# A change to a kernel

A Trainium2 kernel in raw Bass. Each change is traced through the code before it is run; then its result is given, and at the end why.

## The inputs

The reference program's inputs, by name, type and shape:

~~~text
x: float32 [8, 256, 1024]
itok_B_0_2: int32 [8]
condB_thresholds: float32 [8]
condB_deltas: float32 [8]
condB_zeropoints: float32 [8]
itok_B_3_7: int32 [8]
L0_cond_W: float32 [1024, 1024]
L0_cond_lora_A: float32 [5, 1024, 32]
L0_cond_lora_B_w: float32 [1024, 32]
L2_cond_weight: float32 [8, 1024, 1024]
L3_cond_A: float32 [8, 1024, 16]
L3_cond_B: float32 [8, 16, 1024]
~~~

## The kernel

This version passes the check below. Parts that the changes do not touch are left out, as marked.

~~~python
from contextlib import ExitStack
import concourse.bass as bass
import numpy as np
from concourse import mybir
ALU = mybir.AluOpType
ACT = mybir.ActivationFunctionType
F32 = mybir.dt.float32
F32R = mybir.dt.float32r
F8 = mybir.dt.float8e5
I8 = mybir.dt.int8
I32 = mybir.dt.int32
P = 128
B, S, D = 8, 256, 1024
T = D // P
BW = T * S
HW = BW // 2
CW = BW // 4
HALF = T // 2
QUAD = 32
R0 = 32
R3 = 16
G = 8
TOP_LEVEL = 63.0
# ... lines 24 to 34 stand in the diff
            return ctx.enter_context(nc.sbuf_tensor(name, shape, dt))
        def ps(name, shape):
            return ctx.enter_context(nc.psum_tensor(name, shape, F32))
        def sem(name):
# ... lines 39 to 48 stand in the diff
        cand = sb("cand", [P, CANDS, BW], F32)
        mask = sb("mask", [P, MASKS, BW], F8)
        x3 = sb("x3", [P, BW], F32)
        a0_raw = sb("a0_raw", [P, T, R0], F32)
        a0_split = sb("a0_split", [P, T, 4, R0], F32R)
        b0_split = sb("b0_split", [P, D], F32R)
        low_split = sb("low_split", [P, S], F32R)
        b3_raw = sb("b3_raw", [P, T, R3], F32)
        b3_wide = sb("b3_wide", [P, T, 4, QUAD], F32)
        a3_raw = sb("a3_raw", [P, D], F32)
        a3_split = sb("a3_split", [P, D], F32R)
        bx_split = sb("bx_split", [P, S], F32R)
        ident = sb("ident", [P, P], F32)
        table_warmup = sb("table_warmup", [P, 1], F32)
        thr = sb("thr", [P, G], F32)
        delta = sb("delta", [P, G], F32)
        zp = sb("zp", [P, G], F32)
        sorted_thr = sb("sorted_thr", [P, G], F32)
        thr_bias = sb("thr_bias", [P, G], F32)
        inv_delta = sb("inv_delta", [P, G], F32)
        top = sb("top", [P, G], F32)
        lower = sb("lower", [P, G], F32)
        upper = sb("upper", [P, G], F32)
        label_ids = sb("label_ids", [1, B], I32)
        adapter_ids = sb("adapter_ids", [1, B], I32)
        l0_ps = ps("l0_ps", [P, 2, HW])
        l2_ps = ps("l2_ps", [P, 2, CW])
        l3_ps = ps("l3_ps", [P, CW])
        bx_ps = ps("bx_ps", [P, CW])
        ids_loaded = sem("ids_loaded")
        params_loaded = sem("params_loaded")
        b0_loaded = sem("b0_loaded")
        w0_loaded = [sem(f"w0_loaded{o}") for o in range(T)]
        x_loaded = [sem(f"x_loaded{h}") for h in range(2)]
        a0_loaded = sem("a0_loaded")
        w2_loaded = [sem(f"w2_loaded{q}") for q in range(4)]
        b3_loaded = sem("b3_loaded")
        a3_loaded = sem("a3_loaded")
        out_stored = [sem(f"out_stored{q}") for q in range(4)]
        ident_zeroed = sem("ident_zeroed")
        ident_ready = sem("ident_ready")
        gaps_zeroed = sem("gaps_zeroed")
        param_step = sem("param_step")
        diag_added = sem("diag_added")
        w0_hi_done = sem("w0_hi_done")
        w0_split_done = sem("w0_split_done")
        b0_hi_done = sem("b0_hi_done")
        b0_split_done = sem("b0_split_done")
        x_hi_done = sem("x_hi_done")
        x_split_done = sem("x_split_done")
        a0_hi_done = sem("a0_hi_done")
        a0_split_done = sem("a0_split_done")
# ... lines 101 to 107 stand in the diff
        rounded = sem("rounded")
        masked = sem("masked")
        scaled = sem("scaled")
        clipped = sem("clipped")
        merged = sem("merged")
        x2_done = sem("x2_done")
        l2_done = sem("l2_done")
        x3_done = sem("x3_done")
        b3_done = sem("b3_done")
        a3_hi_done = sem("a3_hi_done")
        a3_split_done = sem("a3_split_done")
        bx_done = sem("bx_done")
        bx_hi_done = sem("bx_hi_done")
        bx_split_done = sem("bx_split_done")
        l3_done = sem("l3_done")
        out_done = sem("out_done")
        def units_of(b):
            return [u for u, unit in enumerate(UNITS) if unit[0] == b]
        def x2_count(b):
            return units_of(b)[-1] + 1
        def x2_unit(u):
            b, first, n = UNITS[u]
            return x2[:, b % SLOTS, first:first + n]
        def l2_bank(b, q):
# ... lines 132 to 139 stand in the diff
            def load_x(b):
                for h in range(2):
                    cols = slice(h * HW, (h + 1) * HW)
                    sp.dma_start(x_raw[:, cols], x[b, :, cols]).then_inc(x_loaded[h], 16)
            def load_a0(b):
# ... lines 145 to 161 stand in the diff
                else:
                    sp.wait_ge(b3_done, b)
                    sp.wait_ge(a3_split_done, b)
                sp.dma_start(b3_raw[:, :, :].rearrange("p k r -> p (k r)"),
                             b3[bass.ds(adapter, 1)].rearrange("l p w -> p (l w)")).then_inc(b3_loaded, 16)
                for q in range(4):
                    sp.dma_start(a3_raw[q * QUAD:q * QUAD + R3, :],
                                 a3[bass.ds(adapter, 1)].rearrange("l r w -> r (l w)")).then_inc(a3_loaded, 16)
            def load_batch(b):
                sp.wait_ge(x_split_done, 2 * b)
                load_x(b)
                sp.wait_ge(a0_split_done, b)
                load_a0(b)
            def store(b, q):
                sp.wait_ge(out_done, b * 4 + q + 1)
                sp.dma_start(out[b, q], x3[:, q * CW:(q + 1) * CW]).then_inc(out_stored[q], 16)
            sp.dma_start(x_raw[:, 0:HW], x[0, :, 0:HW]).then_inc(x_loaded[0], 16)
            load_w0(0)
# ... lines 180 to 213 stand in the diff
                sp.wait_ge(out_stored[q], 16 * B)
        @block.gpsimd
        def _(pool):
            pool.memset(ident[:, :], 0.0).then_inc(ident_zeroed, 1)
            pool.wait_ge(ident_zeroed, 1)
            pool.affine_select(out=ident[:, :], in_=ident[:, :], compare_op=ALU.not_equal, fill=1.0,
                               base=0, pattern=[[-1, P]], channel_multiplier=1).then_inc(ident_ready, 1)
            pool.memset(b3_wide[:, :, :, :], 0.0).then_inc(gaps_zeroed, 1)
            pool.wait_ge(b0_split_done, 1)
            pool.memset(a3_raw[:, :], 0.0).then_inc(gaps_zeroed, 1)
            pool.wait_ge(gaps_zeroed, 2)
            for b in range(B):
                pool.wait_ge(b3_loaded, (b + 1) * 16)
                if b > 0:
                    pool.wait_ge(bx_done, b)
                pool.tensor_copy(b3_wide[:, :, :, 0:R3],
                                 b3_raw[:, :, :].unsqueeze(2).to_broadcast([P, T, 4, R3])).then_inc(b3_done, 1)
                pool.wait_ge(b3_done, b + 1)
        @block.scalar
        def _(act):
# ... lines 234 to 249 stand in the diff
                    act.wait_ge(low_done, b)
                act.activation(a0_split[:, :, :, :], a0_raw[:, :, :].unsqueeze(2).to_broadcast([P, T, 4, R0]),
                               ACT.Copy).then_inc(a0_hi_done, 1)
            def split_batch(b):
                split_x(b, 0)
                split_x(b, 1)
                split_a0(b)
            def low_rank_hi(b):
                act.wait_ge(low_done, b + 1)
                if b > 0:
                    act.wait_ge(l0_done, 2 * b)
                act.activation(low_split[:, :], bx_ps[:, 0:S], ACT.Copy).then_inc(low_hi_done, 1)
            def drain_l0(b, h):
                act.wait_ge(l0_done, 2 * b + h + 1)
                if b >= SLOTS:
                    act.wait_ge(x3_done, 4 * (b - SLOTS) + 4)
                act.activation(x2[:, b % SLOTS, h * HW:(h + 1) * HW], l0_ps[:, h, :], ACT.Copy).then_inc(x0_done, 1)
            def split_a3(b):
                act.wait_ge(a3_loaded, (b + 1) * 64)
                if b > 0:
                    act.wait_ge(l3_done, 4 * b)
                act.activation(a3_split[:, :], a3_raw[:, :], ACT.Copy).then_inc(a3_hi_done, 1)
            def split_bx(b):
                act.wait_ge(bx_done, b + 1)
                if b > 0:
                    act.wait_ge(l3_done, 4 * b)
# ... lines 276 to 282 stand in the diff
                act.activation(magnitude[:, 0:n], x2_unit(u), ACT.Abs).then_inc(mag_done, 1)
            def candidate(u, j):
                b, first, n = UNITS[u]
# ... lines 286 to 292 stand in the diff
                               scale=inv_delta[:, k:k + 1]).then_inc(rounded, 1)
            def test(u, j):
                n = UNITS[u][2]
                m = u * (G - 1) + j - 1
                k = G - 1 - j
                if m >= MASKS:
                    before, i = divmod(m - MASKS, G - 1)
                    act.wait_ge(merged, before * G + i + 2)
                act.activation(mask[:, m % MASKS, 0:n], magnitude[:, 0:n], ACT.Relu, bias=thr_bias[:, k:k + 1],
# ... lines 302 to 358 stand in the diff
                candidate(u, 1)
                act.wait_ge(mag_done, u + 1)
                for j in range(1, G):
                    test(u, j)
                    if j + 1 < G:
                        candidate(u, j + 1)
                    between(u, j)
            act.wait_ge(ident_ready, 1)
            act.activation(table_warmup[:, :], ident[:, 0:1], ACT.Abs)
            split_x(0, 0)
            split_w0(0)
            split_x(0, 1)
            split_a0(0)
            split_w0(1)
            act.wait_ge(b0_loaded, 4 * 16)
            act.activation(b0_split[:, :], a3_raw[:, :], ACT.Copy, scale=0.5).then_inc(b0_hi_done, 1)
            low_rank_hi(0)
            for n in range(2, T):
                split_w0(n)
            drain_l0(0, 0)
# ... lines 379 to 401 stand in the diff
                dve.tensor_tensor(a0_split[:, :, 2, :], a0_raw[:, :, :], a0_split[:, :, 2, :].bitcast(F32),
                                  ALU.subtract).then_inc(a0_split_done, 1)
            def split_batch(b):
                split_x(b, 0)
                split_x(b, 1)
                split_a0(b)
            def low_rank_lo(b):
                rows = slice(3 * QUAD, 4 * QUAD)
                dve.wait_ge(low_hi_done, b + 1)
                dve.tensor_tensor(low_split[rows, :], bx_ps[rows, 0:S], low_split[rows, :].bitcast(F32),
                                  ALU.subtract).then_inc(low_split_done, 1)
            def split_a3(b):
                rows = slice(2 * QUAD, 4 * QUAD)
                dve.wait_ge(a3_hi_done, b + 1)
                dve.tensor_tensor(a3_split[rows, :], a3_raw[rows, :], a3_split[rows, :].bitcast(F32),
                                  ALU.subtract).then_inc(a3_split_done, 1)
            def split_bx(b):
                dve.wait_ge(bx_hi_done, b + 1)
                for q in (1, 3):
                    rows = slice(q * QUAD, (q + 1) * QUAD)
                    dve.tensor_tensor(bx_split[rows, :], bx_ps[rows, 0:S], bx_split[rows, :].bitcast(F32),
                                      ALU.subtract).then_inc(bx_split_done, 1)
            def drain_l2(b, q):
                cols = slice(q * CW, (q + 1) * CW)
                if b > 0:
                    dve.wait_ge(out_stored[q], 16 * b)
                dve.wait_ge(l2_done, b * 4 + q + 1)
                dve.tensor_tensor(x3[:, cols], l2_bank(b, q), x2[:, b % SLOTS, cols], ALU.add).then_inc(x3_done, 1)
# ... lines 430 to 436 stand in the diff
                k = G - 1 - j
                t = cand[:, c % CANDS, 0:n]
                dve.wait_ge(rounded, c + 1)
                dve.tensor_scalar(t, t, -ROUND, delta[:, k:k + 1], ALU.add, ALU.mult).then_inc(scaled, 1)
            def clip(u, j):
                n = UNITS[u][2]
                c = u * G + j
                k = G - 1 - j
                t = cand[:, c % CANDS, 0:n]
                dve.wait_ge(scaled, c + 1)
                dve.tensor_scalar(t, t, lower[:, k:k + 1], upper[:, k:k + 1], ALU.max, ALU.min).then_inc(clipped, 1)
            def merge(u, j):
                n = UNITS[u][2]
                c = u * G + j
                y = quant[:, 0:n]
                t = cand[:, c % CANDS, 0:n]
                dve.wait_ge(clipped, c + 1)
                if j == 0:
                    dve.wait_ge(mag_done, u + 1)
                    if u > 0:
                        dve.wait_ge(x2_done, u)
                    dve.scalar_tensor_tensor(y, magnitude[:, 0:n], sorted_thr[:, G - 1:G], t, ALU.is_gt, ALU.mult)\
                        .then_inc(merged, 1)
                else:
                    m = u * (G - 1) + j - 1
                    dve.wait_ge(masked, m + 1)
                    dve.wait_ge(merged, c)
# ... lines 464 to 523 stand in the diff
                        split_bx(s - 1)
# ... lines 525 to 548 stand in the diff
                for j in range(G):
                    if j + 1 < G:
                        scale(u, j + 1)
                    merge(u, j)
                    if j + 1 < G:
                        clip(u, j + 1)
                    between(u, j)
                dve.wait_ge(merged, (u + 1) * G)
                dve.tensor_tensor(x2_unit(u), x2_unit(u), quant[:, 0:UNITS[u][2]], ALU.add).then_inc(x2_done, 1)
            dve.wait_ge(ident_ready, 1)
            add_diag(0)
            split_x(0, 0)
            split_w0(0)
            split_x(0, 1)
            add_diag(1)
            split_a0(0)
            split_w0(1)
            add_diag(2)
            rows = slice(QUAD, 2 * QUAD)
            dve.wait_ge(b0_hi_done, 1)
            dve.scalar_tensor_tensor(b0_split[rows, :], a3_raw[rows, :], 0.5,
                                     b0_split[rows, :].bitcast(F32), ALU.mult, ALU.subtract).then_inc(b0_split_done, 1)
            low_rank_lo(0)
            for n in range(2, T):
                if n + 1 < T:
                    add_diag(n + 1)
                split_w0(n)
            dve.wait_ge(params_loaded, 3 * 16)
            dve.max(sorted_thr[:, :], thr[:, :]).then_inc(param_step, 1)
            dve.reciprocal(inv_delta[:, :], delta[:, :]).then_inc(param_step, 1)
            dve.tensor_scalar(top[:, :], zp[:, :], -1.0, TOP_LEVEL, ALU.mult, ALU.add).then_inc(param_step, 1)
            dve.scalar_tensor_tensor(lower[:, :], zp[:, :], -1.0, delta[:, :], ALU.mult, ALU.mult)\
                .then_inc(param_step, 1)
            dve.wait_ge(param_step, 3)
            dve.tensor_tensor(upper[:, :], top[:, :], delta[:, :], ALU.mult).then_inc(param_step, 1)
            dve.tensor_scalar(thr_bias[:, :], sorted_thr[:, :], -STEEP, None, ALU.mult).then_inc(param_step, 1)
            dve.wait_ge(param_step, 6)
            for u in range(len(UNITS)):
# ... lines 587 to 592 stand in the diff
                finish(b, q)
        @block.tensor
        def _(pe):
            def main0(b, o):
                h = o // HALF
                dst = l0_ps[:, h, (o % HALF) * S:(o % HALF + 1) * S]
                if o == h * HALF and b > 0:
                    pe.wait_ge(x0_done, 2 * (b - 1) + h + 1)
                if b == 0:
                    pe.wait_ge(w0_hi_done, ORDER.index(o) + 1)
                for half in range(2):
                    if o == 0:
                        pe.wait_ge(x_split_done, 2 * b + half + 1)
                    for w, v in ((w0_hi, x_hi), (w0_hi, x_lo), (w0_lo, x_hi)):
# ... lines 607 to 616 stand in the diff
                if o == 0:
                    pe.wait_ge(low_split_done, b + 1)
                    if b == 0:
                        pe.wait_ge(b0_split_done, 1)
                last = nc.tensor.matmul(dst, b0_split[:, o * P:(o + 1) * P], low_split[:, :], start=False, stop=True)
                if o in (HALF - 1, T - 1):
                    last.then_inc(l0_done, 1)
            def low_rank0(b, after):
                pe.wait_ge(x_split_done, 2 * b + 2)
                pe.wait_ge(a0_split_done, b + 1)
                if after > 0:
                    pe.wait_ge(bx_split_done, 2 * after)
# ... lines 629 to 652 stand in the diff
                if q == 0:
                    pe.wait_ge(x2_done, x2_count(b))
                    if b > 0:
                        pe.wait_ge(out_done, 4 * b - 1)
                else:
                    if q > 1:
                        pe.wait_ge(x3_done, b * 4 + q - 1)
# ... lines 660 to 666 stand in the diff
                b = B - 1
                if half == 0:
                    pe.wait_ge(x0_done, 2 * B)
                pe.wait_ge(x2_done, x2_count(b) - 1 + half)
                for q in range(4):
                    if half == 0:
# ... lines 673 to 730 stand in the diff
           L0_cond_lora_A, L0_cond_lora_B_w, L2_cond_weight, L3_cond_A, L3_cond_B):
    import concourse.bacc as bacc
    from concourse.bass_utils import run_bass_kernel_spmd
    def tiles_of_weights(w):
        w = np.asarray(w)
        lead = w.shape[:-2]
        n = len(lead)
        w = w.reshape(*lead, T, P, T, P)
        return np.ascontiguousarray(w.transpose(*range(n), n, n + 3, n + 2, n + 1)).reshape(*lead, T, P, T * P)
    x = np.asarray(x)
    arrays = {
        "x": x.reshape(B, S, T, P).transpose(0, 3, 2, 1).reshape(B, P, BW),
        "labels": np.asarray(itok_B_0_2),
        "adapters": np.asarray(itok_B_3_7),
        "thresholds": np.asarray(condB_thresholds),
        "deltas": np.asarray(condB_deltas),
        "zeropoints": np.asarray(condB_zeropoints),
        "w0": tiles_of_weights(L0_cond_W),
        "a0": np.asarray(L0_cond_lora_A).reshape(-1, T, P, R0).transpose(0, 2, 1, 3).reshape(-1, P, T * R0),
        "b0": np.asarray(L0_cond_lora_B_w).T,
        "w2": tiles_of_weights(L2_cond_weight).reshape(-1, 4, 2, P, T * P).transpose(0, 1, 3, 2, 4),
        "b3": np.asarray(L3_cond_B).reshape(-1, R3, T, P).transpose(0, 3, 2, 1).reshape(-1, P, T * R3),
# ... lines 753 to 758 left out
    out = nc.dram_tensor("out", (B, 4, P, CW), F32, kind="ExternalOutput").ap()
    build(nc, *args, out)
    got = run_bass_kernel_spmd(nc, [arrays], core_ids=[0]).results[0]["out"]
    return np.ascontiguousarray(got.reshape(B, 4, P, 2, S).transpose(0, 4, 1, 3, 2)).reshape(B, S, D)
~~~

## The check

Each version is built for the chip and then run in the instruction-level simulator with its race detector on. The run must end, and the outputs must be finite and agree with the reference within bounds. A version can fail by a data race, a semaphore race, a deadlock, NaN or inf, wrong values, a read of memory that it has not written, or a refusal by the build. The simulator fills memory that was never written with NaN and refuses most reads of bytes that still belong to an earlier tile.

## Change 1, to the kernel above

~~~diff
--- before.py
+++ after.py
@@ -24,11 +24,14 @@
 ROUND = 12582912.0
 CANDS = 3
 MASKS = 3
-SLOTS = 3
+SLOTS = 2
+CHUNKS = 3
 STEEP = 2.0 ** 60
-UNITS = ((0, 0, HW), (0, HW, HW)) + tuple((b, 0, BW) for b in range(1, B - 1)) + ((B - 1, 0, HW), (B - 1, HW, HW))
+LAST_SPLIT = 5
+UNITS = ((0, 0, HW), (0, HW, HW)) + tuple((b, 0, BW) for b in range(1, B - 1))\
+    + ((B - 1, 0, LAST_SPLIT * S), (B - 1, LAST_SPLIT * S, BW - LAST_SPLIT * S))
 ORDER = (0, 2, 1, 3, 4, 6, 5, 7)
-AHEAD = (20, 28, 32, 40, 48, 56, 64, 64)
+AHEAD = (21, 28, 36, 43, 50, 57, 64, 64)
 def build(nc, x, labels, adapters, thresholds, deltas, zeropoints, w0, a0, b0, w2, b3, a3, out):
     with ExitStack() as ctx:
         def sb(name, shape, dt):
@@ -39,10 +42,10 @@
             return ctx.enter_context(nc.semaphore(name))
         w0_hi = sb("w0_hi", [P, T, T * P], F32R)
         w0_lo = sb("w0_lo", [P, T, T * P], F32R)
-        w2_sb = sb("w2_sb", [P, T, T * P], F32)
+        w2_sb = sb("w2_sb", [P, CHUNKS, 2, T * P], F32)
         x_raw = sb("x_raw", [P, BW], F32)
-        x_hi = sb("x_hi", [P, BW], F32R)
-        x_lo = sb("x_lo", [P, BW], F32R)
+        x_hi = sb("x_hi", [P, 2, BW], F32R)
+        x_lo = sb("x_lo", [P, 2, BW], F32R)
         x2 = sb("x2", [P, SLOTS, BW], F32)
         quant = sb("quant", [P, BW], F32)
         magnitude = sb("magnitude", [P, BW], F32)
@@ -101,7 +104,6 @@
         low_done = sem("low_done")
         low_hi_done = sem("low_hi_done")
         low_split_done = sem("low_split_done")
-        x_half_free = sem("x_half_free")
         l0_done = sem("l0_done")
         x0_done = sem("x0_done")
         mag_done = sem("mag_done")
@@ -132,8 +134,21 @@
             if b == B - 1:
                 return l0_ps[:, q // 2, (q % 2) * CW:(q % 2 + 1) * CW]
             return l2_ps[:, q % 2, :]
-        def l3_bank(q):
+        def l3_bank(b, q):
+            if b == B - 1:
+                return l0_ps[:, q // 2, (q % 2) * CW:(q % 2 + 1) * CW]
+            if b == B - 2 and q == 3:
+                return bx_ps[:, :]
             return l3_ps[:, :] if q in (0, 3) else l2_ps[:, q - 1, :]
+        def w0_stage(n):
+            return w2_sb[:, n // 2 % CHUNKS, n % 2, :]
+        def w2_tile(b, o):
+            if b == B - 1 and o >= T - 2:
+                return x2[:, (B - 2) % SLOTS, (o % 2) * T * P:(o % 2 + 1) * T * P]
+            return w2_sb[:, (4 * b + o // 2) % CHUNKS, o % 2, :]
+        def x0_halves(u):
+            b, first, n = UNITS[u]
+            return 2 * b + (first + n + HW - 1) // HW
         block = ctx.enter_context(nc.Block())
         @block.sync
         def _(sp):
@@ -145,17 +160,25 @@
                 label = sp.value_load(label_ids[0:1, b:b + 1], min_val=0, max_val=a0.shape[0] - 1)
                 sp.dma_start(a0_raw[:, :, :].rearrange("p k r -> p (k r)"),
                              a0[bass.ds(label, 1)].rearrange("l p w -> p (l w)")).then_inc(a0_loaded, 16)
-            def load_w0(o):
-                sp.dma_start(w2_sb[:, o, :], w0[o]).then_inc(w0_loaded[o], 16)
+            def load_w0(n):
+                if n >= 2 * CHUNKS:
+                    sp.wait_ge(w0_split_done, n - 2 * CHUNKS + 1)
+                sp.dma_start(w0_stage(n), w0[ORDER[n]]).then_inc(w0_loaded[n], 16)
             def adapter_of(b):
                 return sp.value_load(adapter_ids[0:1, b:b + 1], min_val=0, max_val=b3.shape[0] - 1)
             def load_w2(b, q, adapter):
-                if b == 0:
-                    sp.wait_ge(w0_split_done, (3, 4, 7, 8)[q])
+                c = 4 * b + q
+                if b == B - 1 and q == 3:
+                    sp.wait_ge(x3_done, 4 * (B - 1))
+                    dst = x2[:, (B - 2) % SLOTS, :]
                 else:
-                    sp.wait_ge(l2_done, (b - 1) * 4 + q + 1)
-                sp.dma_start(w2_sb[:, 2 * q:2 * q + 2, :], w2[bass.ds(adapter, 1), q].rearrange("l p o w -> p (l o) w"))\
-                  .then_inc(w2_loaded[q], 16)
+                    if c < CHUNKS:
+                        sp.wait_ge(w0_split_done, (7, 8, 6)[q])
+                    else:
+                        sp.wait_ge(l2_done, c - CHUNKS + 1)
+                    dst = w2_sb[:, c % CHUNKS, :, :].rearrange("p o w -> p (o w)")
+                sp.dma_start(dst, w2[bass.ds(adapter, 1), q].rearrange("l p o w -> p (l o) w")
+                             .rearrange("p o w -> p (o w)")).then_inc(w2_loaded[q], 16)
             def load_adapter(b, adapter):
                 if b == 0:
                     sp.wait_ge(gaps_zeroed, 2)
@@ -180,34 +203,31 @@
             sp.dma_start(x_raw[:, HW:BW], x[0, :, HW:BW]).then_inc(x_loaded[1], 16)
             sp.dma_start(label_ids[:, :], labels.rearrange("(a n) -> a n", a=1)).then_inc(ids_loaded, 16)
             sp.dma_start(adapter_ids[:, :], adapters.rearrange("(a n) -> a n", a=1)).then_inc(ids_loaded, 16)
-            load_w0(2)
+            load_w0(1)
             sp.wait_ge(ids_loaded, 2 * 16)
             load_a0(0)
             for q in range(4):
                 sp.dma_start(a3_raw[q * QUAD:(q + 1) * QUAD, :], b0).then_inc(b0_loaded, 16)
-            load_w0(1)
+            load_w0(2)
             for dst, src in ((thr, thresholds), (delta, deltas), (zp, zeropoints)):
                 sp.dma_start(dst[:, :], src.rearrange("(a n) -> a n", a=1).to_broadcast([P, G]))\
                   .then_inc(params_loaded, 16)
-            for o in ORDER[3:]:
-                load_w0(o)
+            for n in range(3, T):
+                load_w0(n)
             load_batch(1)
             adapter = adapter_of(0)
-            for q in range(4):
+            for q in (2, 0, 1):
                 load_w2(0, q, adapter)
             load_adapter(0, adapter)
             load_batch(2)
             for s in range(1, B + 1):
+                load_w2(s - 1, 3, adapter)
                 if s < B:
                     adapter = adapter_of(s)
-                    load_w2(s, 0, adapter)
-                    if s + 2 < B and s > 2:
-                        load_batch(s + 2)
-                    for q in range(1, 4):
+                    load_batch(s + 2) if s + 2 < B else None
+                    for q in range(3):
                         load_w2(s, q, adapter)
                     load_adapter(s, adapter)
-                    if s <= 2:
-                        load_batch(s + 2)
                 for q in range(4):
                     store(s - 1, q)
             for q in range(4):
@@ -234,16 +254,13 @@
             def split_w0(n):
                 o = ORDER[n]
                 act.wait_ge(diag_added, n + 1)
-                act.activation(w0_hi[:, o, :], w2_sb[:, o, :], ACT.Copy).then_inc(w0_hi_done, 1)
+                act.activation(w0_hi[:, o, :], w0_stage(n), ACT.Copy).then_inc(w0_hi_done, 1)
             def split_x(b, h):
                 cols = slice(h * HW, (h + 1) * HW)
                 act.wait_ge(x_loaded[h], (b + 1) * 16)
-                if b > 0:
-                    if h == 0:
-                        act.wait_ge(x_half_free, b)
-                    else:
-                        act.wait_ge(l0_done, 2 * b)
-                act.activation(x_hi[:, cols], x_raw[:, cols], ACT.Copy).then_inc(x_hi_done, 1)
+                if b > 1:
+                    act.wait_ge(l0_done, 2 * (b - 1))
+                act.activation(x_hi[:, b % 2, cols], x_raw[:, cols], ACT.Copy).then_inc(x_hi_done, 1)
             def split_a0(b):
                 act.wait_ge(a0_loaded, (b + 1) * 16)
                 if b > 0:
@@ -276,7 +293,7 @@
                 act.activation(bx_split[:, :], bx_ps[:, 0:S], ACT.Copy).then_inc(bx_hi_done, 1)
             def take_magnitude(u):
                 b, first, n = UNITS[u]
-                act.wait_ge(x0_done, 2 * b + (first + n) // HW)
+                act.wait_ge(x0_done, x0_halves(u))
                 if u > 0:
                     act.wait_ge(merged, (u - 1) * G + 1)
                     act.wait_ge(masked, u * (G - 1))
@@ -286,7 +303,7 @@
                 c = u * G + j
                 k = G - 1 - j
                 if j == 0:
-                    act.wait_ge(x0_done, 2 * b + (first + n) // HW)
+                    act.wait_ge(x0_done, x0_halves(u))
                 if c >= CANDS:
                     act.wait_ge(merged, c - CANDS + 1)
                 act.activation(cand[:, c % CANDS, 0:n], x2_unit(u), ACT.Identity, bias=ROUND,
@@ -302,57 +319,39 @@
                                scale=STEEP, saturate=False).then_inc(masked, 1)
             def between(u, j):
                 s = UNITS[u][0]
-                if s == 0:
-                    if u == 0 and j == 4:
+                if u == 0:
+                    if j == 1:
                         split_batch(1)
+                    if j == 3:
                         drain_l0(0, 1)
-                    if u == 0 and j == 7:
+                    if j == 5:
                         low_rank_hi(1)
-                    if u == 1 and j == 1:
+                elif u == 1:
+                    if j == 1:
+                        split_batch(2)
                         drain_l0(1, 0)
-                    if u == 1 and j == 5:
-                        split_batch(2)
-                    if u == 1 and j == 7:
+                    if j == 4:
                         drain_l0(1, 1)
+                    if j == 6:
                         low_rank_hi(2)
-                elif s == 1:
-                    if j == 1:
-                        drain_l0(2, 0)
-                    if j == 2:
-                        split_a3(0)
-                    if j == 7:
-                        split_bx(0)
-                        split_batch(3)
-                        drain_l0(2, 1)
-                elif s == 2:
-                    if j == 1:
-                        low_rank_hi(3)
-                    if j == 2:
-                        drain_l0(3, 0)
-                    if j == 3:
-                        split_a3(1)
-                    if j == 7:
-                        split_bx(1)
-                        drain_l0(3, 1)
                 elif s < B - 1:
-                    if j == 1:
-                        split_batch(s + 1)
+                    if j == 1 and s + 2 < B:
+                        split_batch(s + 2)
                     if j == 3:
                         split_a3(s - 1)
-                    if j == 4:
-                        low_rank_hi(s + 1)
+                    if j == 4 and s + 2 < B:
+                        low_rank_hi(s + 2)
                     if j == 6:
                         split_bx(s - 1)
+                        drain_l0(s + 1, 0)
                     if j == 7:
-                        drain_l0(s + 1, 0)
                         drain_l0(s + 1, 1)
+                elif u == len(UNITS) - 2:
+                    if j == 2:
+                        split_a3(s - 1)
                 else:
-                    if u == x2_count(s) - 2 and j == 2:
-                        split_a3(s - 1)
-                    if u == x2_count(s) - 1 and j == 2:
+                    if j == 1:
                         split_bx(s - 1)
-                    if u == x2_count(s) - 1 and j == 5:
-                        split_a3(s)
             def quantise(u):
                 candidate(u, 0)
                 take_magnitude(u)
@@ -379,23 +378,24 @@
             act.wait_ge(param_step, 6)
             for u in range(len(UNITS)):
                 quantise(u)
+            split_a3(B - 1)
             split_bx(B - 1)
         @block.vector
         def _(dve):
             def add_diag(n):
                 o = ORDER[n]
-                dve.wait_ge(w0_loaded[o], 16)
-                d = w2_sb[:, o, o * P:(o + 1) * P]
+                dve.wait_ge(w0_loaded[n], 16)
+                d = w0_stage(n)[:, o * P:(o + 1) * P]
                 dve.tensor_tensor(d, d, ident[:, :], ALU.add).then_inc(diag_added, 1)
             def split_w0(n):
                 o = ORDER[n]
                 dve.wait_ge(w0_hi_done, n + 1)
-                dve.tensor_tensor(w0_lo[:, o, :], w2_sb[:, o, :], w0_hi[:, o, :].bitcast(F32),
+                dve.tensor_tensor(w0_lo[:, o, :], w0_stage(n), w0_hi[:, o, :].bitcast(F32),
                                   ALU.subtract).then_inc(w0_split_done, 1)
             def split_x(b, h):
                 cols = slice(h * HW, (h + 1) * HW)
                 dve.wait_ge(x_hi_done, 2 * b + h + 1)
-                dve.tensor_tensor(x_lo[:, cols], x_raw[:, cols], x_hi[:, cols].bitcast(F32),
+                dve.tensor_tensor(x_lo[:, b % 2, cols], x_raw[:, cols], x_hi[:, b % 2, cols].bitcast(F32),
                                   ALU.subtract).then_inc(x_split_done, 1)
             def split_a0(b):
                 dve.wait_ge(a0_hi_done, b + 1)
@@ -430,7 +430,7 @@
             def finish(b, q):
                 cols = slice(q * CW, (q + 1) * CW)
                 dve.wait_ge(l3_done, b * 4 + q + 1)
-                dve.tensor_tensor(x3[:, cols], l3_bank(q), x3[:, cols], ALU.add).then_inc(out_done, 1)
+                dve.tensor_tensor(x3[:, cols], l3_bank(b, q), x3[:, cols], ALU.add).then_inc(out_done, 1)
             def scale(u, j):
                 n = UNITS[u][2]
                 c = u * G + j
@@ -464,60 +464,29 @@
                     dve.copy_predicated(y, mask[:, m % MASKS, 0:n].bitcast(I8), t).then_inc(merged, 1)
             def between(u, j):
                 s = UNITS[u][0]
-                if s == 0:
-                    if u == 0 and j == 4:
+                if u == 0:
+                    if j == 1:
                         split_batch(1)
-                    if u == 0 and j == 7:
+                    if j == 5:
                         low_rank_lo(1)
-                    if u == 1 and j == 5:
+                elif u == 1:
+                    if j == 1:
                         split_batch(2)
-                    if u == 1 and j == 7:
+                    if j == 6:
                         low_rank_lo(2)
-                elif s == 1:
-                    if j == 2:
-                        split_a3(0)
-                        drain_l2(0, 0)
-                    if j == 3:
-                        drain_l2(0, 1)
-                    if j == 5:
-                        drain_l2(0, 2)
-                    if j == 6:
-                        drain_l2(0, 3)
-                    if j == 7:
-                        split_bx(0)
-                        split_batch(3)
-                elif s == 2:
-                    if j == 0:
-                        for q in range(4):
-                            finish(0, q)
+                elif s < B - 1:
                     if j == 1:
-                        low_rank_lo(3)
-                    if j == 3:
-                        split_a3(1)
-                        drain_l2(1, 0)
-                    if j == 4:
-                        drain_l2(1, 1)
-                    if j == 5:
-                        drain_l2(1, 2)
-                    if j == 6:
-                        drain_l2(1, 3)
-                    if j == 7:
-                        split_bx(1)
-                elif s < B - 1:
-                    if j == 0:
-                        for q in range(4):
-                            if s == 3:
-                                finish(1, q)
-                    if j == 1:
-                        split_batch(s + 1)
+                        if s + 2 < B:
+                            split_batch(s + 2)
                         drain_l2(s - 1, 0)
                     if j == 2:
                         drain_l2(s - 1, 1)
                     if j == 3:
                         split_a3(s - 1)
+                    if j == 4:
                         drain_l2(s - 1, 2)
-                    if j == 4:
-                        low_rank_lo(s + 1)
+                        if s + 2 < B:
+                            low_rank_lo(s + 2)
                     if j == 5:
                         drain_l2(s - 1, 3)
                     if j == 6:
@@ -525,24 +494,14 @@
                     if j == 7:
                         for q in range(4):
                             finish(s - 1, q)
+                elif u == len(UNITS) - 2:
+                    if j == 2:
+                        split_a3(s - 1)
+                    if j in (1, 3, 5, 7):
+                        drain_l2(s - 1, j // 2)
                 else:
-                    if u == x2_count(s) - 2:
-                        if j == 3:
-                            split_a3(s - 1)
-                            drain_l2(s - 1, 0)
-                        if j == 5:
-                            drain_l2(s - 1, 1)
-                        if j == 7:
-                            drain_l2(s - 1, 2)
-                    else:
-                        if j == 1:
-                            drain_l2(s - 1, 3)
-                        if j == 3:
-                            split_bx(s - 1)
-                        if j == 5:
-                            for q in range(4):
-                                finish(s - 1, q)
-                            split_a3(s)
+                    if j == 1:
+                        split_bx(s - 1)
             def quantise(u):
                 scale(u, 0)
                 clip(u, 0)
@@ -587,6 +546,9 @@
                 quantise(u)
             b = B - 1
             for q in range(4):
+                finish(b - 1, q)
+            split_a3(b)
+            for q in range(4):
                 drain_l2(b, q)
             split_bx(b)
             for q in range(4):
@@ -607,10 +569,8 @@
                         if b == 0 and w is w0_lo and half == 0:
                             pe.wait_ge(w0_split_done, ORDER.index(o) + 1)
                         for k in range(half * HALF, (half + 1) * HALF):
-                            last = nc.tensor.matmul(dst, w[:, o, k * P:(k + 1) * P], v[:, k * S:(k + 1) * S],
-                                                    start=(v is x_hi and w is w0_hi and k == 0), stop=False)
-                    if o == T - 1 and half == 0:
-                        last.then_inc(x_half_free, 1)
+                            nc.tensor.matmul(dst, w[:, o, k * P:(k + 1) * P], v[:, b % 2, k * S:(k + 1) * S],
+                                             start=(v is x_hi and w is w0_hi and k == 0), stop=False)
             def close0(b, o):
                 h = o // HALF
                 dst = l0_ps[:, h, (o % HALF) * S:(o % HALF + 1) * S]
@@ -629,24 +589,21 @@
                 for v in (x_hi, x_lo):
                     for k in range(T):
                         last = nc.tensor.matmul(bx_ps[:, 0:S], a0_split[:, k, :, :].rearrange("p q r -> p (q r)"),
-                                                v[:, k * S:(k + 1) * S],
+                                                v[:, b % 2, k * S:(k + 1) * S],
                                                 start=(v is x_hi and k == 0), stop=(v is x_lo and k == T - 1))
                 last.then_inc(low_done, 1)
-            def tile0(n, low_first):
+            def tile0(n):
                 b, i = divmod(n, T)
                 o = ORDER[i]
-                if low_first:
-                    main0(b, o)
+                main0(b, o)
+                if b > 2:
                     close0(b, o)
                 elif i == 0:
-                    main0(b, o)
-                    low_rank0(b, max(b - 2, 0))
+                    low_rank0(b, 0)
                 elif i == 1:
-                    main0(b, o)
                     close0(b, ORDER[0])
                     close0(b, o)
                 else:
-                    main0(b, o)
                     close0(b, o)
             def layer2(b, q):
                 pe.wait_ge(w2_loaded[q], (b + 1) * 16)
@@ -660,7 +617,7 @@
                 for i in range(2):
                     o = 2 * q + i
                     for k in range(T):
-                        last = nc.tensor.matmul(l2_bank(b, q)[:, i * S:(i + 1) * S], w2_sb[:, o, k * P:(k + 1) * P],
+                        last = nc.tensor.matmul(l2_bank(b, q)[:, i * S:(i + 1) * S], w2_tile(b, o)[:, k * P:(k + 1) * P],
                                                 x2[:, b % SLOTS, k * S:(k + 1) * S], start=(k == 0), stop=(k == T - 1))
                 last.then_inc(l2_done, 1)
             def last_layer2(half):
@@ -673,58 +630,63 @@
                         pe.wait_ge(w2_loaded[q], (b + 1) * 16)
                     for i in range(2):
                         o = 2 * q + i
-                        for k in range(half * HALF, (half + 1) * HALF):
+                        for k in (range(LAST_SPLIT), range(LAST_SPLIT, T))[half]:
                             last = nc.tensor.matmul(l2_bank(b, q)[:, i * S:(i + 1) * S],
-                                                    w2_sb[:, o, k * P:(k + 1) * P],
+                                                    w2_tile(b, o)[:, k * P:(k + 1) * P],
                                                     x2[:, b % SLOTS, k * S:(k + 1) * S],
                                                     start=(i == 0 and k == 0), stop=(i == 1 and k == T - 1))
                     if half == 1:
                         last.then_inc(l2_done, 1)
-            def low_rank3(b, after):
-                pe.wait_ge(b3_done, b + 1)
-                pe.wait_ge(low_split_done, after)
-                for k in range(T):
-                    if k % 2 == 0:
-                        pe.wait_ge(x3_done, b * 4 + k // 2 + 1)
+            def low_rank3(b, q):
+                if q == 0:
+                    pe.wait_ge(b3_done, b + 1)
+                    pe.wait_ge(low_split_done, min(b + 4, B))
+                    if b == B - 1:
+                        pe.wait_ge(out_done, 4 * b)
+                pe.wait_ge(x3_done, b * 4 + q + 1)
+                for k in (2 * q, 2 * q + 1):
                     last = nc.tensor.matmul(bx_ps[:, 0:S], b3_wide[:, k, :, :].rearrange("p q r -> p (q r)"),
                                             x3[:, k * S:(k + 1) * S], start=(k == 0), stop=(k == T - 1))
-                last.then_inc(bx_done, 1)
+                if q == 3:
+                    last.then_inc(bx_done, 1)
             def layer3(b, q):
                 if q == 0:
                     pe.wait_ge(bx_split_done, 2 * (b + 1))
                     pe.wait_ge(a3_split_done, b + 1)
-                if q == 3:
+                if q == 3 and b < B - 2:
                     pe.wait_ge(out_done, 4 * b + 1)
                 for i in range(2):
                     o = 2 * q + i
-                    last = nc.tensor.matmul(l3_bank(q)[:, i * S:(i + 1) * S], a3_split[:, o * P:(o + 1) * P],
+                    last = nc.tensor.matmul(l3_bank(b, q)[:, i * S:(i + 1) * S], a3_split[:, o * P:(o + 1) * P],
                                             bx_split[:, :], start=True, stop=True)
                 last.then_inc(l3_done, 1)
             for n in range(AHEAD[0]):
-                tile0(n, False)
-            for s in range(1, B):
-                early = s > 2 and s + 1 < B
+                tile0(n)
+            for s in range(1, B - 1):
                 for q in range(4):
-                    if q == 3 and early:
-                        low_rank0(s + 1, s - 1)
+                    if q == 3 and s + 2 < B:
+                        low_rank0(s + 2, s - 1)
                     layer2(s - 1, q)
-                tiles = range(AHEAD[s - 1], AHEAD[s])
-                for i, n in enumerate(tiles):
-                    tile0(n, early)
-                    if i == 0:
-                        low_rank3(s - 1, min(n // T + 1, B))
+                for i, n in enumerate(range(AHEAD[s - 1], AHEAD[s])):
+                    tile0(n)
                     if i == 2:
+                        for q in range(4):
+                            low_rank3(s - 1, q)
+                    if i == 3:
                         for q in range(3):
                             layer3(s - 1, q)
-                    if i == min(4, len(tiles) - 1):
+                    if i == 4:
                         layer3(s - 1, 3)
-                if not tiles:
-                    low_rank3(s - 1, B)
-                    for q in range(4):
-                        layer3(s - 1, q)
+            for q in range(4):
+                layer2(B - 2, q)
+            for q in range(4):
+                low_rank3(B - 2, q)
             last_layer2(0)
+            for q in range(4):
+                layer3(B - 2, q)
             last_layer2(1)
-            low_rank3(B - 1, B)
+            for q in range(4):
+                low_rank3(B - 1, q)
             for q in range(4):
                 layer3(B - 1, q)
 def kernel(x, itok_B_0_2, condB_thresholds, condB_deltas, condB_zeropoints, itok_B_3_7, L0_cond_W,
~~~

### Trace

1. Inventory in diff order.
 - Constants: `SLOTS` 3→2, `CHUNKS = 3`, units of the last batch split at column 1280, new `AHEAD`.
 - Buffers: `w2_sb` [P,3,2,1024]; `x_hi`/`x_lo` gain two slots.
 - `x_half_free` is removed.
 - `l3_bank(b, q)`, `w0_stage`, `w2_tile`, `x0_halves` are added.
 - SP: `load_w0(n)` staged through `w2_sb`, `load_w2` waits and destinations, new load order.
 - ACT: `split_w0`, `split_x`, `take_magnitude`, `candidate`, `between`.
 - DVE: `add_diag`, splits, `finish`, `between`, tail.
 - PE: `main0`, `low_rank0`, `tile0`, `layer2`, `last_layer2`, `low_rank3`, `layer3`, new schedule.

2. Space. `BW` = 2048, so 8 KiB per fp32 row. `w2_sb` goes 32→24 KiB, `x2` goes 24→16, and `x_hi` and `x_lo` go from 16 to 32 together. The net is -8 -8 +16 = 0. PSUM allocations are unchanged at 4+2+1+1 = 8 banks. Closed by the zero growth.

3. `w0_stage(n)` is `w2_sb[:, n // 2 % CHUNKS, n % 2, :]`. By hand: n=0,1 → chunk 0; n=2,3 → chunk 1; n=4,5 → chunk 2; n=6 → (6//2)%3 = 0, half 0; n=7 → (7//2)%3 = 0, half 1. `load_w0(6)` waits `w0_split_done` 1 and `load_w0(7)` waits 2 (`n - 2 * CHUNKS + 1`). DVE increments that semaphore in n order, each after `w0_hi_done` n+1, so n=0 and n=1 have been read by both engines. The reload of chunk 0 is covered.

4. Who reads the staged rows last, and does the first `w2` load wait for them? The last reader of row n is DVE `split_w0(n)`: `w0_lo[:, o, :], w0_stage(n), w0_hi...`, whose completion makes `w0_split_done` n+1. Chunk 0 is therefore free at 8, chunk 1 at 4, chunk 2 at 6.

5. `load_w2(0, q)` has c = q < 3 and runs `sp.wait_ge(w0_split_done, (7, 8, 6)[q])`. q=2: waits 6, writes chunk 2, needs 6, sound. q=1: waits 8, writes chunk 1, needs 4, sound. q=0: waits 7, writes `w2_sb[:, 0, :, :]`, both halves, and needs 8.
 At 7, `split_w0(6)` is complete. Half 1 of chunk 0 still holds row n=7, whose reads are ACT `split_w0(7)` into `w0_hi` and DVE `split_w0(7)` into `w0_lo`. The DVE read is the increment to 8 itself, so it is never before the value 7.

6. Does some earlier SP wait supply the missing order? The SP queue before this DMA holds `load_w0` waits of at most 2, `ids_loaded`, and `load_batch(1)` with `x_split_done` 2 and `a0_split_done` 1. It also holds the wait for 6 of q=2. None follows `split_w0(7)` on DVE, where both `split_batch`-type work and a0 precede n=2. The order `for q in (2, 0, 1)` puts the wait for 8 after the q=0 DMA. Nor do the readers wait for anything that would place them before the DMA: ACT waits `diag_added` 8, DVE waits `w0_hi_done` 8.

7. Is it close in time? DVE's loop is `add_diag(n + 1)` then `split_w0(n)`; after the increment to 7 comes `split_w0(7)`, 1024 fp32 elements of two-source subtraction at one per cycle, about 1.1 µs or more. The Trainium skill's DMA page puts the first byte of a sync-queue DMA at about 0.6 µs. The two can overlap. With SP ready at the wait, the write and the DVE read of the same bytes have nothing between them. A race detector that judges by order would see it whichever lands first.

8. Remaining places, start of pipeline. `split_x(b, h)` for b>1 waits `l0_done` 2(b-1). For b=3, value 4 means batch 1's last close has completed; matmuls complete in program order (the skill's TensorE page), and `low_rank0(1, 0)` is earlier. Slot 1 is free. For b=1 the slot is fresh.

9. Unit 2 (s=1). ACT j=4 `low_rank_hi(3)` waits `low_done` 4 and `l0_done` 6. PE issues `low_rank0(3, 0)` before `layer2(0, 3)`, then tiles 21..23 finish batch 2. `layer2(0,3)` wants `x3_done` 2, given by DVE j=2. No cycle. Then `low_rank3(0, 0)` wants `low_split_done` 4, from DVE j=4, and its last quarter wants `x3_done` 4, from j=5. ACT's `split_bx(0)` at j=6 follows. `drain_l0(2, 0)` wants `x3_done` 4, also met. Tile 24 wants `x0_done` 5, from that drain. `layer3(0, 3)` after tile 25 wants `out_done` 1, given by DVE j=7's first `finish`. This chain runs.

10. Middle `w2` trips. c=4 writes chunk 1 and waits `l2_done` 2, the count after c=1; c=6 writes chunk 0 and waits 4, the count after c=3. `c - CHUNKS + 1` is exact for c ≥ 3.

11. Tail. `load_w2(7, 3)` writes `x2` slot 0 after `x3_done` 28; batch 6's layer-2 matmuls and drains are past by then, and batch 7 occupies slot 1. `w2_tile` names o=6,7 as columns 0..1023 and 1024..2047 of that slot, matching the 2048-wide load. `l3_bank(6, 3)` is `bx_ps`, written after `bx_split_done` 14, so its readers are done; `low_rank3(7, 0)` waits `out_done` 28 before reuse. `last_layer2(0)` contracts five blocks, matching 5·256 columns of the first unit, and waits `x0_done` 16. `x0_halves` of that unit is 14+(1280+1023)//1024 = 16.

12. Weighing. Nothing found deadlocks, and space and tail hold. The single fault is step 5: the DMA for `w2` q=0 is released at `w0_split_done` 7 while row n=7 in the same chunk is freed only at 8. It sits at start-up and does not depend on data. Wrong `w0_lo` values could follow, but the unordered pair is met first. The forecast is a data race on `w2_sb` chunk 0, half 1.

Verdict before the run: it fails with a data race (chance of passing: 4 in 100).

### Result

The version failed with a data race.

~~~text
RaceCondition: Single-core race (core 0)
WRITE(w2_sb) without proper synchronization with prior op READ(w2_sb) which is DVE instruction #21, but this WRITE is only synchronized with DVE instructions through #20. The current op is SDMA packets on HWDGE queue of SP (qSPDynamicHW) engines 0,1,2,3,4,5,6,7,8,9,10,11,12,13,14,15 (#24 on engine 0).
Prior Instruction I-1274 : DVE TensorTensor wait:S[w0_hi_done]>=8 out=[dt.float32r@w0_lo_set+7168:[[8192, 128], [1, 1024]]] in=[dt.float32@w2_sb_set+1024:[[6144, 128], [1, 1024]], dt.float32@w0_hi_set+7168:[[8192, 128], [1, 1024]]] op=AluOpType.subtract  update:S[w0_split_done]++1
Current Instruction I-126 :  SP DMACopy out=[dt.float32@w2_sb_set:[[6144, 128], [1, 2048]], R64[SP_bcreg0_lo:SP_bcreg0_hi]] in=[dt.float32@w2_set:R[SP_tmp_124][[2048, 128], [1, 2048]], R64[SP_bcreg0_lo:SP_bcreg0_hi]] queue=qSPDynamicHW mode=Copy oob_is_err=True cce_op=AluOpType.bypass single_packet=False ant_dge_precooked=True  update:S[w2_loaded0]+=16
~~~

## Trying a fix

Step 5 found it: I-126 writes chunk 0 at 7, while I-1274, DVE #21, makes `w0_split_done` 8; the repair waits 8. Separately, `store(6, 0)` heads `load_w2(7, 3)` on SP, yet its `out_done` 25 needs `layer3(6, 0)`, behind `last_layer2(0)`, which waits for that load.

~~~diff
--- before.py
+++ after.py
@@ -174,5 +174,5 @@
                 else:
                     if c < CHUNKS:
-                        sp.wait_ge(w0_split_done, (7, 8, 6)[q])
+                        sp.wait_ge(w0_split_done, (8, 8, 6)[q])
                     else:
                         sp.wait_ge(l2_done, c - CHUNKS + 1)
@@ -222,5 +222,6 @@
             load_batch(2)
             for s in range(1, B + 1):
-                load_w2(s - 1, 3, adapter)
+                if s < B:
+                    load_w2(s - 1, 3, adapter)
                 if s < B:
                     adapter = adapter_of(s)
@@ -229,4 +230,6 @@
                         load_w2(s, q, adapter)
                     load_adapter(s, adapter)
+                    if s == B - 1:
+                        load_w2(s, 3, adapter)
                 for q in range(4):
                     store(s - 1, q)
~~~

Count 8 follows both readers of row 7, and nothing they need is queued behind that wait. The last `w2` load now precedes `store(6, 0)`; its `x3_done` 28 comes from `drain_l2(6, 3)`, which needs only batch 5's stores, so the cycle opens. Its destination and loads per semaphore stay unchanged, as does space. The remaining risk is a second hidden ordering fault in the new schedule; the counts recomputed here show none. Chance of passing: 87 in 100.

The patched version deadlocked.

~~~text
DeadlockException: Deadlock detected!
simulate(): machine quiescent with 13 timeline(s) still parked — deadlock:
  Core 0: DVE waits for ACT, ACT waits for PE, PE waits for DVE.
  Core 0: DVE is stuck at I-1588 (TensorTensor, kernel.py:414): low_hi_done (Sem138) is 4 and must be >= 5. ACT I-898 (Activation, kernel.py:281) would add 1, but ACT is stuck at it; 3 more instructions would add to it.
  Core 0: ACT is stuck at I-898 (Activation, kernel.py:281): l0_done (Sem140) is 7 and must be >= 8. PE I-3304 (Matmult, kernel.py:584) would add 1, but comes 33 instructions after I-3268, where PE is stuck; 8 more instructions would add to it.
  Core 0: PE is stuck at I-3268 (EventSemaphore, just before kern
~~~

### A second try, on top of the first

The first fault is gone, and a second one that it hid now shows. DVE's `low_rank_lo(4)` needs `low_hi_done` 5 from ACT I-898, which waits for `l0_done` 8. That count comes from `close0` of tile 31, PE I-3304. With `AHEAD` 28 and 36, tile 31 is i = 3 of s = 2, but `low_rank3(1, 0)` is issued after i = 2. It likely holds I-3268 (the message is cut): it waits for `low_split_done` 5, and 8 + 24 + 1 = 33 matmuls end at I-3304. The same slip follows with starts 36, 43 and 50, where tiles 39, 47 and 55 come at i = 3, 4 and 5. The new `AHEAD` line set it off. That wait guards `bx_ps`, so the starts must become 29, 37, 45 and 53, while s = 5 and s = 6 keep five tiles for `layer3`.

~~~diff
--- before.py
+++ after.py
@@ -32,5 +32,5 @@
     + ((B - 1, 0, LAST_SPLIT * S), (B - 1, LAST_SPLIT * S, BW - LAST_SPLIT * S))
 ORDER = (0, 2, 1, 3, 4, 6, 5, 7)
-AHEAD = (21, 28, 36, 43, 50, 57, 64, 64)
+AHEAD = (21, 29, 37, 45, 53, 58, 64, 64)
 def build(nc, x, labels, adapters, thresholds, deltas, zeropoints, w0, a0, b0, w2, b3, a3, out):
     with ExitStack() as ctx:
~~~

Tiles 31, 39, 47 and 55 now fall at i = 2, before each `low_rank3`, as tile 23 already does. The loops hold 8, 8, 8, 8, 5 and 6 tiles, so i = 4 always occurs. Tiles moved earlier wait for `x0_done` counts that ACT gives at j = 6 or 7 of the same unit, after inputs PE has already issued. The risk is a cycle through tiles 56 and 57 or in the tail; recounting shows none. Chance of passing: 88 in 100.

The patched version passed the check.

The run confirms three repairs together: the wait for 8, the moved `w2` load and the new `AHEAD` starts. The first two were also run without the third, and that run deadlocked; none was tested alone, nor was the patched version run on a chip. They cure the race and open both cycles, giving up part of the change's tile spread over s. By the code, moving `low_rank3` right behind the tile that closes batch s + 1, with the `layer3` calls kept behind it, would also serve (not run), so "the starts must become 29, 37, 45 and 53" is too strong. "which needs only batch 5's stores" is false: `drain_l2(6, 3)` also waits `l2_done` 28. The first try's "the counts recomputed here show none" missed the s = 2 cycle. "The new `AHEAD` line set it off" is false for that cycle: s = 2 starts at tile 28 under the old line too. What is new there is `low_rank0(4, 1)` ahead of `layer2(1, 3)`, and with it the wait of `low_rank3(1, 0)` for `low_split_done` 5.

## Why change 1 failed

The deciding rule comes from the code and the message: a buffer may be refilled only when every read of its old bytes is ordered before the refill. Before the change each row of `w0` had its own place in `w2_sb`, and the waits (3, 4, 7, 8) each followed the last read of the pair to be overwritten.

On a chip. A chip could be harmed (not run). The engines are ordered only by semaphores, so row 7's low part could be computed from the adapter's weights.

For the two cycles the rule is that an engine may not wait for a count that hangs on work queued behind that wait. Before the change `low_rank3` asked only for the low-rank split of the batch whose tile had just been issued, which that batch's `close0` needs anyway. After it, `low_rank3(s - 1, 0)` asks for the split of batch s + 2 (up to the last batch), and ACT's half of that split waits until batch s + 1 is closed. All four `w2` loads of a batch also stood before the previous batch's stores.

The trace in hindsight. The forecast of a data race was right. Steps 4 to 6 decided it, and they hold.

Step 12 is false in "Nothing found deadlocks, and space and tail hold" and in "The single fault". Step 11 checked the tail's bytes and counts but not the order of SP's queue, where the last `w2` load stood behind batch 6's stores. Step 9 is right about s = 1, where tile 23 gives `l0_done` 6 before `low_rank3(0, 0)`, but the trace never repeats that walk for s = 2, where batch 3 ends at tile 31.

The race result tests neither cycle. The second run met the one at s = 2. No run met the one in the tail, because the first patch had already moved that load; it rests on the code alone. The patched version passed with both opened.

To carry over. When a staging buffer is folded into fewer chunks, recompute for each refill the count at which the last row in that chunk has been read. When a load moves behind stores on one queue, follow what those stores wait for back to the load's own consumer. When a schedule's table, its order of calls or a wait in it changes, repeat the walk for every stage: a wait can come to stand in front of the tile that would satisfy it, even in a stage whose start did not move.
